# Cross-attention with layer norm, then a routed expert feed-forward

A Trainium2 kernel in raw Bass, and a series of changes to it. Each change is traced through the code, then its result is given.

The attention part runs one software pipeline, `ATTENTION.run`, on all five engines: step t works on several 128-row tiles at different stages, with unrolled steps around a loop whose body holds 8 steps. Tensor fills two PSUM banks, `turn[0]` and `turn[1]`, in the fixed order of TURNS; scalar copies each bank out; for probs, ctx and qk turns that copy is the high part of a split, and vector computes the low part. Vector writes finished rows into `row[k]`, double-buffered by batch parity, sync stores them to `out`, and gpsimd scatters them into `slots` by routed expert. A second pipeline reads `slots`, runs each expert's two matmuls and scatters the results to the output rows. Semaphore counts computed from the step number order the steps across engines; in the loop they advance with the pass.

## The inputs

The reference program's inputs, by name, type and shape:

~~~text
x: float32 [16, 512, 256]
ctx_1024: float32 [16, 1601, 256]
mask_BxSxS2_ik1: int32 [16, 512, 1601]
L0_xattn_Wq: float32 [256, 256]
L0_xattn_bq: float32 [256]
L0_xattn_Wk: float32 [256, 256]
L0_xattn_bk: float32 [256]
L0_xattn_Wv: float32 [256, 256]
L0_xattn_bv: float32 [256]
L0_xattn_ln_gamma: float32 [256]
L0_xattn_ln_beta: float32 [256]
L0_ffn_wg: float32 [256, 8]
L0_ffn_w1: float32 [8, 256, 1024]
L0_ffn_b1: float32 [8, 1024]
L0_ffn_w2: float32 [8, 1024, 256]
L0_ffn_b2: float32 [8, 256]
~~~

## The kernel

This version passes the check below. Parts that the changes do not touch are left out, as marked.

~~~python
from contextlib import ExitStack
import concourse.bass as bass
from concourse import mybir
ALU = mybir.AluOpType
ACT = mybir.ActivationFunctionType
AX = mybir.AxisListType
F32 = mybir.dt.float32
F32R = mybir.dt.float32r
BF16 = mybir.dt.bfloat16
I32 = mybir.dt.int32
U32 = mybir.dt.uint32
P = 128
NB, SQ, D = 16, 512, 256
SK = 1601
KT = D // P
QT = SQ // P
NT = NB * QT
JF = SK // P
JR = SK - JF * P
JT = JF + 1
PIECES = [(0, 4), (4, 7), (7, 10), (10, JT)]
CH = 512
NC = (SK + CH - 1) // CH
CW = 2 * ((SK + 2 * NC - 1) // (2 * NC))
SKP = NC * CW
EXPERTS, HID = 8, 1024
TOKENS = NB * SQ
CAP = TOKENS // EXPERTS
ROW = D + 4
SCALE = 1.0 / float(D) ** 0.5
EPS = 1e-5
MASKED = -1e30
NOWHERE = 65536.0
SCATTERED = [(0, 1), (2,), (3,), ()]
FIRST_STEP, LAST_STEP = -QT, NT + QT
class Pipeline:
    def __init__(self, name, first, loop_from, period, loops, last):
        self.name = name
        self.first, self.loop_from, self.period, self.loops, self.last = first, loop_from, period, loops, last
    def run(self, eng, step):
        counts = [eng.alloc_register(f"{self.name}{n}") for n in range(3)]
        for t in range(self.first, self.loop_from):
            step(At(self, t))
        with eng.Fori(0, self.loops) as it:
            for u in range(self.period):
                step(At(self, self.loop_from + u, it, counts))
        for t in range(self.loop_from + self.loops * self.period, self.last + 1):
            step(At(self, t))
class At:
    def __init__(self, pipe, t, it=None, counts=()):
        self.pipe, self.t, self.it, self.counts = pipe, t, it, counts
        self.batch, self.quarter = t // QT, t % QT
# ... lines 53 to 59 left out
    def count(self, f):
        v = self.value(f)
        assert not isinstance(v, int) or v > 0, "a wait for nothing"
        return v
    def ahead(self, eng, *fs):
        counts = [self.count(f) for f in fs]
        for n, v in enumerate(counts):
            if not isinstance(v, int):
                eng.reg_mov(self.counts[n], v)
                counts[n] = self.counts[n]
        return counts
ATTENTION = Pipeline("attention", FIRST_STEP, 2 * QT, 2 * QT, NB // 2 - 2, LAST_STEP)
def tile_ok(t):
    return 0 <= t < NT
def batch_ok(b):
    return 0 <= b < NB
def turn_groups(t):
# ... lines 77 to 105 left out
SETUP_TURNS = [("setup", 0, n) for n in range(3)]
SPLIT_KINDS = ("probs", "ctx", "qk")
TURNS = SETUP_TURNS + [g for t in range(FIRST_STEP, LAST_STEP + 1) for g in turn_groups(t)]
TURN_NO = {g: n for n, g in enumerate(TURNS)}
SPLITS = {g: n for n, g in enumerate(g for g in TURNS if g[0] in SPLIT_KINDS)}
SETUP_SMALL = [("setup", 0)]
READ_BY_ACT = ("logits",)
SMALLS = SETUP_SMALL + [g for t in range(FIRST_STEP, LAST_STEP + 1) for g in small_groups(t)]
SMALL_NO = {g: n for n, g in enumerate(SMALLS)}
SMALL_READ = {g: n for n, g in enumerate(g for g in SMALLS if g[0] not in READ_BY_ACT)}
def nth(table, group, t0, per=1):
    kind, of, *rest = group
    def f(t):
        shift = (t - t0) // per
        return table[(kind, of + shift, *rest)] + 1
    return f
def attention(nc, dram, keep):
    with ExitStack() as ctx:
        def sb(name, shape, dt=F32):
            return ctx.enter_context(nc.sbuf_tensor(name, shape, dt))
        def sem(name):
            return ctx.enter_context(nc.semaphore(name))
# ... lines 128 to 204 left out
        scores = ctx.enter_context(nc.psum_tensor("scores", [P, NC, CH], F32))
        turn = [ctx.enter_context(nc.psum_tensor(f"turn{n}", [P, CH], F32)) for n in range(2)]
        outp = ctx.enter_context(nc.psum_tensor("outp", [P, CH], F32))
        small = ctx.enter_context(nc.psum_tensor("small", [P, CH], F32))
        S = {}
        for name in ("consts weights_in bcast_in blank_set blanks_out "
                     "turn_full turn_evac turn_low small_full small_read logits_read setup_done "
                     "x_in ctx_in0 ctx_in1 ctx_in2 ctx_in3 mask_in xres_in0 xres_in1 xres_in2 xres_in3 "
                     "scores_full mask_ready max_raw max_full max_neg exp_done sum_inv "
                     "out_full attn_ready ctx_hi_done ctx_lo_done xres_beta "
                     "value_set bn1_set mv1_set var1 rstd1 scaled_set x1_done bn2_set mv2_set var2 rstd2 xn2_done "
                     "bnx_set mvx_set varx rstdx xnorm_done "
                     "best_set below_set gates_done tied_set pick_set onehot_done added_set count_set countb_set "
                     "placed_set place_set base_set over_set part_set slot_ready gsum_set gate_done token_set token_next "
                     "store0 store1 scatter0 scatter1").split():
            S[name] = sem(name)
        MET = (S["consts"], 14)
        store_done = [S["store0"], S["store1"]]
        scatter_done = [S["scatter0"], S["scatter1"]]
        ctx_in_done = [S[f"ctx_in{n}"] for n in range(QT)]
        xres_in = [S[f"xres_in{n}"] for n in range(4)]
        x_v = dram["x"].rearrange("b (i p) d -> b p i d", p=P)
        ctx_v = dram["ctx"]
        mask_v = dram["mask"].rearrange("b (i p) k -> (b i) p k", p=P)
        x_t = dram["x"].rearrange("b (i p) d -> (b i) p d", p=P)
        out_t = dram["out"].rearrange("b (i p) d -> (b i) p d", p=P)
        slots = dram["slots"]
        def piece_keys(q):
            j0, j1 = PIECES[q]
            return slice(j0 * P, min(j1 * P, SK))
        def piece_in(at, eng):
            loads = 2 if at.quarter == QT - 1 else 1
            eng.wait_ge(ctx_in_done[at.quarter], at.count(lambda t: 16 * loads * (t // QT + 2)))
        block = ctx.enter_context(nc.Block())
        @block.sync
        def _(sp):
# ... lines 241 to 257 left out
            def step(at):
                t, b, r = at.t, at.batch, at.quarter
                if tile_ok(t - 3):
                    count, = at.ahead(sp, lambda t: t - 2)
                    sp.wait_ge(*MET)
                    sp.wait_ge(S["x1_done"], count)
                    sp.dma_start(out_t[at.value(lambda t: t - 3)],
                                 row[(t - 3) // QT % 2][:, (t - 3) % QT, 0:D]).then_inc(store_done[(t - 3) // QT % 2], 16)
                if tile_ok(t + 1):
                    if tile_ok(t):
                        count, = at.ahead(sp, lambda t: t + 1)
                        sp.wait_ge(*MET)
                        sp.wait_ge(S["mask_ready"], count)
                    sp.dma_start(mask_in[:], mask_v[at.value(lambda t: t + 1)]).then_inc(S["mask_in"], 16)
                if tile_ok(t):
                    if tile_ok(t - 4):
                        count, = at.ahead(sp, lambda t: t - 3)
                        sp.wait_ge(*MET)
                        sp.wait_ge(S["x1_done"], count)
                    sp.dma_start(xres[t % 4][:], x_t[at.value(lambda t: t)]).then_inc(xres_in[t % 4], 16)
                if t == -1:
                    sp.wait_ge(S["blank_set"], 3)
                    sp.dma_start(slots.rearrange("(p n) w -> p n w", p=P),
                                 blank[:].unsqueeze(1).broadcast_to([P, TOKENS // P, ROW])) \
                        .then_inc(S["blanks_out"], 16)
                nb, q = (t - 2) // QT + 2, (t - 2) % QT
                if 0 < nb < NB:
                    turn_full, ctx_hi_done, ctx_lo_done = at.ahead(sp, nth(TURN_NO, ("ctx", nb - 1, 2 * q + 1), t, QT),
                        lambda t: t + QT - 1,
                        lambda t: t + QT - 1)
                    sp.wait_ge(*MET)
                    sp.wait_ge(S["turn_full"], turn_full)
                    sp.wait_ge(S["ctx_hi_done"], ctx_hi_done)
                    sp.wait_ge(S["ctx_lo_done"], ctx_lo_done)
                    load_piece(at.value(lambda t: (t - 2) // QT + 2), q)
                if 0 < b + 2 < NB and r == 3:
                    count, = at.ahead(sp, nth(TURN_NO, ("xn", b + 1, 1), t, QT))
                    sp.wait_ge(*MET)
                    sp.wait_ge(S["turn_full"], count)
                    sp.dma_start(xb[:], x_v[at.value(lambda t: t // QT + 2)]).then_inc(S["x_in"], 16)
            ATTENTION.run(sp, step)
            for n in range(2):
                sp.wait_ge(store_done[n], 16 * NT // 2)
                sp.wait_ge(scatter_done[n], 16 * NT // 2)
        @block.gpsimd
        def _(pool):
            g = nc.gpsimd
            g.memset(ident[:], 0.0).then_inc(S["consts"], 1)
            g.memset(tri[:], 0.0).then_inc(S["consts"], 1)
            g.memset(ones[:], 1.0).then_inc(S["consts"], 1)
            g.memset(halves[:], -0.5).then_inc(S["consts"], 1)
            for n in range(2):
                g.memset(mask_add[n][:, SK:SKP], MASKED).then_inc(S["consts"], 1)
                for part in (ctxT_hi[n], ctxT_lo[n]):
                    g.memset(part[:, :, SK:SKP].bitcast(F32), 0.0).then_inc(S["consts"], 1)
            g.iota(rank[:], pattern=[[0, QT], [-1, EXPERTS]], base=EXPERTS, channel_multiplier=0,
                   allow_small_or_imprecise_dtypes=True).then_inc(S["consts"], 1)
            g.iota(token[:], pattern=[[P, QT]], base=0, channel_multiplier=1,
                   allow_small_or_imprecise_dtypes=True).then_inc(S["consts"], 1)
            pool.wait_ge(S["consts"], 12)
            g.affine_select(out=ident[:], in_=ident[:], compare_op=ALU.not_equal, fill=1.0, base=0,
                            pattern=[[-1, P]], channel_multiplier=1).then_inc(S["consts"], 1)
# ... lines 320 to 323 left out
            g.memset(countb[:], 0.0).then_inc(S["blank_set"], 1)
            pool.wait_ge(S["bcast_in"], 48)
            def low_part(at, b, r):
                j0, j1 = PIECES[r]
                full = min(j1, JF)
                par = b % 2
                pool.wait_ge(S["ctx_hi_done"], at.count(lambda t: t + QT + 1))
                last = g.tensor_tensor(out=ctx_lo[par][:, j0:full, :], in0=ctx_in[:, j0:full, :],
                                       in1=ctx_hi[par][:, j0:full, :].bitcast(F32), op=ALU.subtract)
                if j1 == JT:
                    last = g.tensor_tensor(out=ctx_lo[par][0:JR, JF, :], in0=ctx_in[0:JR, JF, :],
                                           in1=ctx_hi[par][0:JR, JF, :].bitcast(F32), op=ALU.subtract)
                last.then_inc(S["ctx_lo_done"], 1)
            def step(at):
                t, b, r = at.t, at.batch, at.quarter
                if tile_ok(t - 3):
                    pool.wait_ge(S["var2"], at.count(lambda t: t - 2))
                    k = (t - 3) // QT % 2
                    g.tensor_tensor(out=row[k][:, (t - 3) % QT, D + 1:D + 2], in0=ve2[:], in1=halves[:, 0:1],
                                    op=ALU.pow).then_inc(S["rstd2"], 1)
                if tile_ok(t - 2):
                    pool.wait_ge(S["var1"], at.count(lambda t: t - 1))
                    g.tensor_tensor(out=rstd1[:], in0=ve1[:], in1=halves[:, 0:1], op=ALU.pow).then_inc(S["rstd1"], 1)
                if batch_ok(b + 1) and r == 0:
                    pool.wait_ge(S["varx"], at.count(lambda t: t // QT + 2))
                    g.tensor_tensor(out=rstdx[:], in0=vex[:], in1=halves[:], op=ALU.pow).then_inc(S["rstdx"], 1)
                if batch_ok(b - 2):
                    k = b % 2
                    if r == 0:
                        slot_ready, gate_done, token_set = at.ahead(
                            pool, lambda t: t // QT - 1, lambda t: t // QT - 1, lambda t: t // QT - 1)
                        pool.wait_ge(*MET)
                        pool.wait_ge(S["slot_ready"], slot_ready)
                        pool.wait_ge(S["gate_done"], gate_done)
                        pool.wait_ge(S["token_set"], token_set)
                    if t == 2 * QT:
                        pool.wait_ge(S["blanks_out"], 16)
                    for i in range(QT) if b - 2 == NB - 1 else SCATTERED[r]:
                        g.indirect_dma_start(
                            out=slots, out_offset=bass.IndirectOffsetOnAxis(ap=slot[k][:, i:i + 1], axis=0),
                            in_=row[k][:, i, :], in_offset=None, bounds_check=TOKENS - 1, oob_is_err=False) \
                            .then_inc(scatter_done[k], 16)
                if batch_ok(b + 1):
                    low_part(at, b + 1, r)
                if tile_ok(t - 1):
                    pool.wait_ge(xres_in[(t - 1) % 4], at.count(lambda t: 16 * ((t - 1) // 4 + 1)))
                    g.tensor_tensor(out=xres[(t - 1) % 4][:], in0=xres[(t - 1) % 4][:], in1=beta_all[:],
                                    op=ALU.add).then_inc(S["xres_beta"], 1)
            ATTENTION.run(pool, step)
        @block.scalar
        def _(act):
            a = nc.scalar
            def evac(at, group, t0, per, out, in_, **kw):
                act.wait_ge(S["turn_full"], at.count(nth(TURN_NO, group, t0, per)))
                a.activation(out, in_, kw.pop("func", ACT.Copy), **kw).then_inc(S["turn_evac"], 1)
            def ctx_high(at, i):
                par = (at.batch + 1) % 2
                g = ("ctx", at.batch + 1, i)
                keys = piece_keys(i // 2)
                evac(at, g, at.t, QT, ctxT_hi[par][:, i % 2, keys], turn[TURN_NO[g] % 2][:, 0:keys.stop - keys.start])
            for n, dst in enumerate((wq_t, wk_t, mqk)):
                act.wait_ge(S["turn_full"], n + 1)
                a.activation(dst[:].rearrange("p k n -> p (k n)"), turn[n % 2][:], ACT.Copy).then_inc(S["turn_evac"], 1)
            def step(at):
                t, b, r = at.t, at.batch, at.quarter
                if tile_ok(t - 1):
                    for c in range(NC):
                        g = ("probs", t - 1, c)
                        bank = turn[TURN_NO[g] % 2]
                        if c < NC - 1:
                            dst, src = probsT_hi[:, 4 * c:4 * c + 4, :].rearrange("p j q -> p (j q)"), bank[:]
                        else:
                            dst, src = probsT_hi[0:JR, JF, :], bank[0:JR, 0:P]
                        evac(at, g, t, 1, dst, src)
                if tile_ok(t - 2):
                    g = ("attn", t - 2, 0)
                    evac(at, g, t, 1, attnT[:].rearrange("p k q -> p (k q)"), turn[TURN_NO[g] % 2][:, 0:KT * P])
                if tile_ok(t):
                    act.wait_ge(S["max_neg"], at.count(lambda t: t + 1))
                    a.activation(probs[:], probs[:], ACT.Exp, bias=negmax[:, t % 2:t % 2 + 1], scale=SCALE,
                                 accum_out=rowsum[:, t % 2:t % 2 + 1]).then_inc(S["exp_done"], 1)
                if batch_ok(b + 1):
                    par = (b + 1) % 2
                    ctx_high(at, 2 * r)
                    piece_in(at, act)
                    j0, j1 = PIECES[r]
                    full = min(j1, JF)
                    last = a.activation(ctx_hi[par][:, j0:full, :], ctx_in[:, j0:full, :], ACT.Copy)
                    if j1 == JT:
                        last = a.activation(ctx_hi[par][0:JR, JF, :], ctx_in[0:JR, JF, :], ACT.Copy)
                    last.then_inc(S["ctx_hi_done"], 1)
                if tile_ok(t - 3):
                    g = ("xn2", t - 3, 0)
                    evac(at, g, t, 1, xn2T[:].rearrange("p k q -> p (k q)"), turn[TURN_NO[g] % 2][:, 0:KT * P])
                if batch_ok(b + 1):
                    ctx_high(at, 2 * r + 1)
# ... lines 420 to 424 left out
                if tile_ok(t - 3):
                    act.wait_ge(S["small_full"], at.count(nth(SMALL_NO, ("logits", t - 3), t)))
                    if (t - 3) % QT == 0 and t - 3 > 0:
                        act.wait_ge(S["below_set"], at.count(lambda t: (t - 3) // QT))
# ... lines 429 to 446 left out
        def _(dve):
            v = nc.vector
            TT, TS, STT = v.tensor_tensor, v.tensor_scalar, v.scalar_tensor_tensor
# ... lines 450 to 462 left out
            def low(at, group, t0, per, out, psum, hi, bias=None):
                dve.wait_ge(S["turn_evac"], at.count(nth(TURN_NO, group, t0, per)))
                if bias is None:
                    ins = TT(out=out, in0=psum, in1=hi.bitcast(F32), op=ALU.subtract)
# ... lines 467 to 488 left out
            def step(at):
                t, b, r = at.t, at.batch, at.quarter
                if tile_ok(t - 1):
                    dve.wait_ge(S["exp_done"], at.count(lambda t: t))
                    v.reciprocal(rsum[:, (t - 1) % 2:(t - 1) % 2 + 1], rowsum[:, (t - 1) % 2:(t - 1) % 2 + 1]) \
                        .then_inc(S["sum_inv"], 1)
                    probs_low(at, 0)
                if tile_ok(t - 3):
                    k, i = (t - 3) // QT % 2, (t - 3) % QT
                    x1 = row[k][:, i, 0:D]
                    dve.wait_ge(S["rstd1"], at.count(lambda t: t - 2))
                    dve.wait_ge(S["xres_beta"], at.count(lambda t: t - 2))
                    dve.wait_ge(S["scaled_set"], at.count(lambda t: t - 2))
                    if i == 0 and (t - 3) // QT >= 2:
                        dve.wait_ge(store_done[k], at.count(lambda t: 16 * QT * ((t - 3) // QT // 2)))
                        dve.wait_ge(scatter_done[k], at.count(lambda t: 16 * QT * ((t - 3) // QT // 2)))
                    STT(out=x1, in0=scaled[:], scalar=rstd1[:], in1=xres[(t - 3) % 4][:],
                        op0=ALU.mult, op1=ALU.add).then_inc(S["x1_done"], 1)
                if tile_ok(t - 1):
                    probs_low(at, 1)
                if tile_ok(t - 3):
                    dve.wait_ge(S["x1_done"], at.count(lambda t: t - 2))
                    v.bn_stats(bn2[:], x1).then_inc(S["bn2_set"], 1)
                if tile_ok(t - 1):
                    probs_low(at, 2)
                if tile_ok(t - 3):
                    bn2_set, = at.ahead(dve, lambda t: t - 2)
                    dve.wait_ge(*MET)
                    dve.wait_ge(S["bn2_set"], bn2_set)
                    v.bn_aggr(mv2[:], bn2[:]).then_inc(S["mv2_set"], 1)
                if tile_ok(t - 1):
                    probs_low(at, 3)
                if tile_ok(t - 3):
                    dve.wait_ge(S["mv2_set"], at.count(lambda t: t - 2))
                    v.tensor_scalar_add(ve2[:], mv2[:, 1:2], EPS).then_inc(S["var2"], 1)
                    v.tensor_copy(row[k][:, i, D:D + 1], mv2[:, 0:1])
                if tile_ok(t):
                    o = t % 2
                    scores_full, mask_ready = at.ahead(dve, lambda t: t + 1,
                        lambda t: t + 1)
                    dve.wait_ge(*MET)
                    dve.wait_ge(S["scores_full"], scores_full)
                    dve.wait_ge(S["mask_ready"], mask_ready)
                    v.tensor_tensor_reduce(out=probs[:].rearrange("p (c w) -> p c w", c=NC), in0=scores[:, :, 0:CW],
                                           in1=mask_add[o][:].rearrange("p (c w) -> p c w", c=NC), scale=1.0,
                                           scalar=-3e38, op0=ALU.add, op1=ALU.max,
                                           accum_out=rowmax[:, o:o + 1]).then_inc(S["max_raw"], 1)
                    kb = kb16[b % 2][:, r:r + 1]
                    dve.wait_ge(S["max_raw"], at.count(lambda t: t + 1))
                    STT(out=fullmax[:, o:o + 1], in0=rowmax[:, o:o + 1], scalar=SCALE, in1=kb,
                        op0=ALU.mult, op1=ALU.add).then_inc(S["max_full"], 1)
                    dve.wait_ge(S["max_full"], at.count(lambda t: t + 1))
                    TT(out=negmax[:, o:o + 1], in0=kb, in1=fullmax[:, o:o + 1], op=ALU.subtract) \
                        .then_inc(S["max_neg"], 1)
                if tile_ok(t - 3):
                    k, i = (t - 3) // QT % 2, (t - 3) % QT
                    if tile_ok(t - 4):
                        dve.wait_ge(S["turn_full"], at.count(nth(TURN_NO, ("xn2", t - 4, 0), t)))
                    dve.wait_ge(S["rstd2"], at.count(lambda t: t - 2))
                    TS(xn2[:], row[k][:, i, 0:D], mv2[:, 0:1], row[k][:, i, D + 1:D + 2], ALU.subtract, ALU.mult) \
                        .then_inc(S["xn2_done"], 1)
                if tile_ok(t + 1):
                    mask_prep(at)
                if batch_ok(b + 1):
                    ctx_low(at, 2 * r)
                if tile_ok(t - 2):
                    dve.wait_ge(S["small_full"], at.count(nth(SMALL_NO, ("value", t - 2), t)))
                    TT(out=value[:], in0=small[:, D:2 * D], in1=bv_all[:], op=ALU.add).then_inc(S["small_read"], 1)
                    dve.wait_ge(S["small_read"], at.count(nth(SMALL_READ, ("value", t - 2), t)))
                    v.bn_stats(bn1[:], value[:]).then_inc(S["bn1_set"], 1)
                    count, = at.ahead(dve, lambda t: t - 1)
                    dve.wait_ge(*MET)
                    dve.wait_ge(S["bn1_set"], count)
                    v.bn_aggr(mv1[:], bn1[:]).then_inc(S["mv1_set"], 1)
# ... lines 563 to 566 left out
                if batch_ok(b + 1):
                    ctx_low(at, 2 * r + 1)
                    par = (b + 1) % 2
                    if r == 0:
# ... lines 571 to 574 left out
                        count, = at.ahead(dve, lambda t: t // QT + 2)
                        dve.wait_ge(*MET)
                        dve.wait_ge(S["bnx_set"], count)
                        for i in range(QT):
# ... lines 579 to 588 left out
                if batch_ok(b + 1):
                    if r == 2:
                        for m in range(KT):
                            g = ("qk", b + 1, m)
                            low(at, g, t, QT, qkT_lo[par][:, m, :], turn[TURN_NO[g] % 2][:], qkT_hi[par][:, m, :],
                                bias=qbias[:, m:m + 1])
                        dve.wait_ge(S["small_full"], at.count(nth(SMALL_NO, ("keybias", b + 1), t, QT)))
                        TS(kb16[par][:], small[:, 16:16 + QT], bqk[:], SCALE, ALU.add, ALU.mult) \
                            .then_inc(S["small_read"], 1)
# ... lines 598 to 602 left out
            def router(at):
# ... lines 604 to 616 left out
                if at.batch - 1 > 0:
                    dve.wait_ge(S["token_next"], at.count(lambda t: t // QT - 1))
                v.tensor_copy(row[k][:, :, D + 3], token[:]).then_inc(S["token_set"], 1)
                dve.wait_ge(S["token_set"], at.count(nbatch))
                v.tensor_scalar_add(token[:], token[:], float(SQ)).then_inc(S["token_next"], 1)
            def places(at):
                k = (at.batch - 1) % 2
                dve.wait_ge(S["small_full"], at.count(nth(SMALL_NO, ("places", at.batch - 1), at.t, QT)))
                TT(out=placed[:], in0=small[:, 32:32 + QT * EXPERTS].rearrange("p (i e) -> p i e", e=EXPERTS),
                   in1=onehot[:], op=ALU.mult).then_inc(S["small_read"], 1)
                v.tensor_reduce(added[:], onehot[:].rearrange("p i e -> p e i"), AX.X, ALU.add) \
                    .then_inc(S["added_set"], 1)
                dve.wait_ge(S["small_read"], at.count(nth(SMALL_READ, ("places", at.batch - 1), at.t, QT)))
                v.tensor_reduce(place[:], placed[:], AX.X, ALU.add).then_inc(S["place_set"], 1)
                dve.wait_ge(S["added_set"], at.count(nbatch))
# ... lines 632 to 640 left out
                dve.wait_ge(S["part_set"], at.count(nbatch))
                TT(out=slot[k][:], in0=slotf[:], in1=over[:], op=ALU.add).then_inc(S["slot_ready"], 1)
                dve.wait_ge(S["gates_done"], at.count(nbatch))
                v.tensor_reduce(gsum[:], gates[:], AX.X, ALU.add).then_inc(S["gsum_set"], 1)
                dve.wait_ge(S["gsum_set"], at.count(nbatch))
                v.reciprocal(row[k][:, :, D + 2], gsum[:]).then_inc(S["gate_done"], 1)
            ATTENTION.run(dve, step)
        @block.tensor
        def _(pe):
            mm = nc.tensor.matmul
            def turn_bank(at, group, t0, per):
# ... lines 652 to 660 left out
                else:
                    pe.wait_ge(S["turn_evac"], at.count(shifted(lambda g: TURN_NO[g] + 1)))
                return turn[n % 2]
            def small_free(at, group, t0, per=1):
                before = SMALLS[SMALL_NO[group] - 1]
                def prior(t):
                    g = SMALLS[nth(SMALL_NO, group, t0, per)(t) - 2]
                    assert g[0] == before[0]
                    return g[1] + 1 if g[0] in READ_BY_ACT else SMALL_READ[g] + 1
                pe.wait_ge(S["logits_read" if before[0] in READ_BY_ACT else "small_read"], at.count(prior))
            def three(out, w_hi, w_lo, m_hi, m_lo, first, last):
                mm(out, w_hi, m_hi, start=first, stop=False)
# ... lines 673 to 676 left out
            for n, w in enumerate((wq, wk)):
                for k in range(KT):
                    for m in range(KT):
                        last = nc.tensor.transpose(turn[n][:, k * D + m * P:k * D + m * P + P],
                                                   w[:, m, k * P:k * P + P], ident[:])
                last.then_inc(S["turn_full"], 1)
            pe.wait_ge(S["turn_evac"], 2)
            for m in range(KT):
                for k in range(KT):
                    last = mm(turn[0][:, m * D:m * D + D], wq_t[:, k, m * P:m * P + P], wk_t[:, k, :],
                              start=(k == 0), stop=(k == KT - 1))
            last.then_inc(S["turn_full"], 1)
            pe.wait_ge(S["setup_done"], 1)
            for w, vec, at0 in ((wk_t, bq, 0), (wq_t, bk, KT)):
# ... lines 691 to 698 left out
            def score_chunk(at, c):
                t, b, r = at.t, at.batch, at.quarter
                par = b % 2
                if c == 0:
                    if tile_ok(t - 1):
                        pe.wait_ge(S["max_raw"], at.count(lambda t: t))
                    if r == 0:
                        pe.wait_ge(S["turn_low"], at.count(nth(SPLITS, ("qk", b, 1), t, QT)))
                if r == 0 and c == NC - 1:
                    pe.wait_ge(S["turn_low"], at.count(nth(SPLITS, ("ctx", b, 2 * c + 1), t, QT)))
                sl = slice(c * CW, c * CW + CW)
                q = slice(r * P, r * P + P)
# ... lines 711 to 715 left out
            def probs_turn(at, c):
# ... lines 717 to 720 left out
                for j in range(4 * c, min(4 * c + 4, JT)):
                    n = P if j < JF else JR
                    o = (j - 4 * c) * P
                    last = nc.tensor.transpose(bank[0:n, o:o + P], probs[:, j * P:j * P + n], ident[:])
                last.then_inc(S["turn_full"], 1)
            def attend(at, j0, j1):
                t = at.t
# ... lines 728 to 733 left out
                for j in range(j0, j1):
                    n = P if j < JF else JR
                    if j % 4 == 0:
                        pe.wait_ge(S["turn_low"], at.count(nth(SPLITS, ("probs", t - 1, j // 4), t)))
                    last = three(outp[:, 0:D], probsT_hi[0:n, j, :], probsT_lo[0:n, j, :],
                                 ctx_hi[par][0:n, j, :], ctx_lo[par][0:n, j, :], j == 0, j == JT - 1)
                if j1 == JT:
                    last.then_inc(S["out_full"], 1)
            def ctx_turn(at, i):
                bank = turn_bank(at, ("ctx", at.batch + 1, i), at.t, QT)
                k, (j0, j1) = i % 2, PIECES[i // 2]
                for j in range(j0, j1):
                    n = P if j < JF else JR
                    o = (j - j0) * P
                    last = nc.tensor.transpose(bank[:, o:o + n], ctx_in[0:n, j, k * P:k * P + P], ident[0:n, 0:n])
                last.then_inc(S["turn_full"], 1)
            def step(at):
                t, b, r = at.t, at.batch, at.quarter
# ... lines 752 to 758 left out
                if tile_ok(t - 2):
                    pe.wait_ge(S["attn_ready"], at.count(lambda t: t - 1))
                    bank = turn_bank(at, ("attn", t - 2, 0), t, 1)
                    for k in range(KT):
                        last = nc.tensor.transpose(bank[:, k * P:k * P + P], attn[:, k * P:k * P + P], ident[:])
                    last.then_inc(S["turn_full"], 1)
                if tile_ok(t - 1):
                    attend(at, 4, 6)
# ... lines 767 to 771 left out
                if tile_ok(t - 2):
                    pe.wait_ge(S["turn_evac"], at.count(nth(TURN_NO, ("attn", t - 2, 0), t)))
                    small_free(at, ("value", t - 2), t)
                    for k in range(KT):
                        last = mm(small[:, D:2 * D], attnT[:, k, :], wv[:, k, :], start=(k == 0), stop=(k == KT - 1))
                    last.then_inc(S["small_full"], 1)
                if tile_ok(t - 3):
                    pe.wait_ge(S["xn2_done"], at.count(lambda t: t - 2))
                    bank = turn_bank(at, ("xn2", t - 3, 0), t, 1)
                    for k in range(KT):
                        last = nc.tensor.transpose(bank[:, k * P:k * P + P], xn2[:, k * P:k * P + P], ident[:])
                    last.then_inc(S["turn_full"], 1)
                if tile_ok(t - 1):
                    attend(at, 8, 10)
# ... lines 786 to 789 left out
                if tile_ok(t - 3):
                    pe.wait_ge(S["turn_evac"], at.count(nth(TURN_NO, ("xn2", t - 3, 0), t)))
                    small_free(at, ("logits", t - 3), t)
                    for k in range(KT):
# ... lines 794 to 832 left out
LAG = 2
HB = HID // P
SG = 512
GROUPS = CAP // SG
ST = SG // P
UNITS = EXPERTS * GROUPS * HB
PER = GROUPS * HB
EXPERT_PIPE = Pipeline("experts", -HB, PER, PER, EXPERTS - 2, UNITS + LAG + 1)
def experts(nc, dram, keep):
    with ExitStack() as ctx:
        def sb(name, shape, dt=F32):
            return ctx.enter_context(nc.sbuf_tensor(name, shape, dt))
        def sem(name):
            return ctx.enter_context(nc.semaphore(name))
# ... lines 847 to 867 left out
        hps = [ctx.enter_context(nc.psum_tensor(f"hps{n}", [P, SG], F32)) for n in range(2)]
        xps = [ctx.enter_context(nc.psum_tensor(f"xps{n}", [P, SG], F32)) for n in range(KT)]
        acc = [ctx.enter_context(nc.psum_tensor(f"acc{n}", [P, SG], F32)) for n in range(ST)]
        S = {}
# ... lines 872 to 875 left out
        MET = (S["b1_in"], 16)
# ... lines 877 to 888 left out
        def _(sp):
            def load(at, dst, src, arrived, used, e_of):
                if e_of(at.t) > 0:
                    count, = at.ahead(sp, lambda n: HB * e_of(n))
                    sp.wait_ge(*MET)
                    sp.wait_ge(used, count)
                sp.dma_start(dst[:], src[at.value(e_of)]).then_inc(arrived, 16)
            def load_rows(at, g_of):
                g = g_of(at.t)
                if g >= 2:
                    count, = at.ahead(sp, lambda n: ST * (g_of(n) - 1))
                    sp.wait_ge(*MET)
                    sp.wait_ge(S["base_set"], count)
                sp.dma_start(rows[g % 2][:], slots_v[at.value(g_of)]).then_inc(rows_in[g % 2], 16)
            def step(at):
                n = at.t
                g, hb = n // HB, n % HB
                if n == -HB:
                    load_rows(at, lambda n: 0)
                    sp.dma_start(b1_in[:], dram["b1"].rearrange("e (h p) -> (e h) p", p=P)).then_inc(S["b1_in"], 16)
                    load(at, w1_in, w1_v, S["w1_arrived"], S["w1_lo_set"], lambda n: 0)
                    load(at, w2_in, w2_v, S["w2_arrived"], S["w2_lo_set"], lambda n: 0)
                    sp.dma_start(b2_all[:], dram["b2"].partition_broadcast(P)).then_inc(S["b2_in"], 16)
                new_expert = n >= 0 and n // PER + 1 < EXPERTS
                if new_expert and n % PER == 0:
                    load(at, w1_in, w1_v, S["w1_arrived"], S["w1_lo_set"], lambda n: n // PER + 1)
                if hb == 2 and group_ok(g + 2):
                    load_rows(at, lambda n: n // HB + 2)
                if new_expert and n % PER == LAG:
                    load(at, w2_in, w2_v, S["w2_arrived"], S["w2_lo_set"], lambda n: n // PER + 1)
            EXPERT_PIPE.run(sp, step)
            for n in range(2):
                sp.wait_ge(out_done[n], 16 * ST * EXPERTS * GROUPS // 2)
        @block.gpsimd
        def _(pool):
            g_ = nc.gpsimd
            def step(at):
                n = at.t
                grp, hb = n // HB, n % HB
                if refresh_ok(n):
                    blk = slice(hb * P, hb * P + P)
                    pool.wait_ge(S["w1_hi_set"], at.count(refreshed))
                    g_.tensor_tensor(out=w1_lo[:, :, blk], in0=w1_in[:, :, blk], in1=w1_hi[:, :, blk].bitcast(F32),
                                     op=ALU.subtract).then_inc(S["w1_lo_set"], 1)
                if refresh_ok(n - LAG):
                    b2 = (n - LAG) % HB
                    pool.wait_ge(S["w2_hi_set"], at.count(lambda n: refreshed(n - LAG)))
                    g_.tensor_tensor(out=w2_lo[:, b2, :], in0=w2_in[:, b2, :], in1=w2_hi[:, b2, :].bitcast(F32),
                                     op=ALU.subtract).then_inc(S["w2_lo_set"], 1)
                if group_ok(grp - 1) and hb in (LAG, LAG + 1):
                    k = (grp - 1) % 2
                    for s in ((0, 1), (2, 3))[hb - LAG]:
                        count, = at.ahead(pool, lambda n: ST * (n // HB - 1) + s + 1)
                        pool.wait_ge(*MET)
                        pool.wait_ge(S["result_set"], count)
                        g_.indirect_dma_start(
                            out=out_rows, out_offset=bass.IndirectOffsetOnAxis(ap=token_of[k][:, s:s + 1], axis=0),
                            in_=result[k][:, s, :], in_offset=None, bounds_check=TOKENS - 1, oob_is_err=False) \
                            .then_inc(out_done[k], 16)
            EXPERT_PIPE.run(pool, step)
        @block.scalar
        def _(act):
            a = nc.scalar
            def step(at):
                n = at.t
                grp, hb = n // HB, n % HB
                if group_ok(grp + 1) and hb >= HB - KT:
                    k = hb - (HB - KT)
                    act.wait_ge(S["x_turned"], at.count(lambda n: KT * (n // HB + 1) + k + 1))
                    a.activation(xT_hi[(grp + 1) % 2][:, k, :], xps[k][:], ACT.Copy).then_inc(S["x_hi"], 1)
                if unit_ok(n):
                    act.wait_ge(S["hid_set"], at.count(lambda n: n + 1))
                    a.activation(hid_hi[n % 4][:], hid[n % 4][:], ACT.Copy).then_inc(S["hid_hi_set"], 1)
                if refresh_ok(n):
                    blk = slice(hb * P, hb * P + P)
                    act.wait_ge(S["w1_arrived"], at.count(lambda n: 16 * (n // PER + 2)))
                    if n >= 0:
                        act.wait_ge(S["hid_full"], at.count(lambda n: n + 1))
                    a.activation(w1_hi[:, :, blk], w1_in[:, :, blk], ACT.Copy).then_inc(S["w1_hi_set"], 1)
                if refresh_ok(n - LAG):
                    b2 = (n - LAG) % HB
                    act.wait_ge(S["w2_arrived"], at.count(lambda n: 16 * ((n - LAG) // PER + 2)))
                    if n - LAG >= 0:
                        act.wait_ge(S["hid_used"], at.count(lambda n: n - LAG + 1))
                    a.activation(w2_hi[:, b2, :], w2_in[:, b2, :], ACT.Copy).then_inc(S["w2_hi_set"], 1)
            EXPERT_PIPE.run(act, step)
        @block.vector
        def _(dve):
            v = nc.vector
            TT, TS, STT = v.tensor_tensor, v.tensor_scalar, v.scalar_tensor_tensor
# ... lines 979 to 1034 left out
        def _(pe):
            mm = nc.tensor.matmul
            def three(out, w_hi, w_lo, m_hi, m_lo, first, last):
                mm(out, w_hi, m_hi, start=first, stop=False)
                mm(out, w_hi, m_lo, start=False, stop=False)
                return mm(out, w_lo, m_hi, start=False, stop=last)
            pe.wait_ge(S["b1_in"], 16)
            nc.tensor.transpose(xps[0][:, 0:EXPERTS * HB], b1_in[:], ident[0:EXPERTS * HB, 0:EXPERTS * HB]) \
                .then_inc(S["b1_full"], 1)
            pe.wait_ge(S["b1_set"], 1)
            def step(at):
                n = at.t
                grp, hb = n // HB, n % HB
                if unit_ok(n):
                    if hb == 0:
                        pe.wait_ge(S["x_lo"], at.count(lambda n: KT * (n // HB + 1)))
                    if grp % 2 == 0:
                        pe.wait_ge(S["w1_lo_set"], at.count(lambda n: n // PER * HB + n % HB + 1))
                    if n >= 2:
                        pe.wait_ge(S["hid_set"], at.count(lambda n: n - 1))
                    blk = slice(hb * P, hb * P + P)
                    for k in range(KT):
                        last = three(hps[n % 2][:], w1_hi[:, k, blk], w1_lo[:, k, blk],
                                     xT_hi[grp % 2][:, k, :], xT_lo[grp % 2][:, k, :], k == 0, k == KT - 1)
                    last.then_inc(S["hid_full"], 1)
                if group_ok(grp + 1) and HB - KT - 1 <= hb < HB - 1:
                    k = hb - (HB - KT - 1)
                    if k == 0:
                        pe.wait_ge(S["xn_set"], at.count(lambda n: n // HB + 2))
                        if grp >= 0:
                            pe.wait_ge(S["x_lo"], at.count(lambda n: KT * (n // HB + 1)))
                    for i in range(ST):
                        last = nc.tensor.transpose(xps[k][:, i * P:i * P + P], xn[:, i, k * P:k * P + P], ident[:])
                    last.then_inc(S["x_turned"], 1)
                u = n - LAG
                if unit_ok(u):
                    ub = u % HB
                    if u // HB % 2 == 0:
                        pe.wait_ge(S["w2_lo_set"], at.count(lambda n: (n - LAG) // PER * HB + (n - LAG) % HB + 1))
                    pe.wait_ge(S["hid_lo_set"], at.count(lambda n: n - LAG + 1))
                    for s in range(ST):
                        if ub == 0 and u >= HB:
                            pe.wait_ge(S["result_set"], at.count(lambda n: ST * ((n - LAG) // HB - 1) + s + 1))
                        q = slice(s * P, s * P + P)
                        last = three(acc[s][:, 0:D], hid_hi[u % 4][:, q], hid_lo[u % 4][:, q],
                                     w2_hi[:, ub, :], w2_lo[:, ub, :], ub == 0, ub == HB - 1)
                    last.then_inc(S["hid_used"], 1)
            EXPERT_PIPE.run(pe, step)
def build(nc, x, ctx_in, mask, wq, bq, wk, bk, wv, bv, gamma, beta, wg, w1, b1, w2, b2, out):
    dram = dict(x=x, ctx=ctx_in, mask=mask, wq=wq, bq=bq, wk=wk, bk=bk, wv=wv, bv=bv, gamma=gamma, beta=beta,
                wg=wg, w1=w1, b1=b1, w2=w2, b2=b2, out=out,
                slots=nc.dram_tensor("slots", [TOKENS, ROW], F32, kind="Internal").ap())
    with nc.sbuf_tensor("ident", [P, P], F32) as ident:
# ... lines 1088 to 1090 left out
_INS = ["x", "ctx_1024", "mask_BxSxS2_ik1", "L0_xattn_Wq", "L0_xattn_bq", "L0_xattn_Wk", "L0_xattn_bk",
        "L0_xattn_Wv", "L0_xattn_bv", "L0_xattn_ln_gamma", "L0_xattn_ln_beta", "L0_ffn_wg", "L0_ffn_w1",
        "L0_ffn_b1", "L0_ffn_w2", "L0_ffn_b2"]
def kernel(**inputs):
# ... lines 1095 to 1099 left out
    for name in _INS:
        a = _np.ascontiguousarray(inputs[name])
        arrays[f"in_{name}"] = a
        args.append(nc.dram_tensor(f"in_{name}", a.shape, mybir.dt.from_np(a.dtype), kind="ExternalInput").ap())
    out = nc.dram_tensor("out", (NB, SQ, D), F32, kind="ExternalOutput").ap()
# ... lines 1105 to 1108 left out
~~~

## The check

Each version is built for the chip and then run in the instruction-level simulator with its race detector on. The run must end, and the outputs must be finite and agree with the reference within bounds. A version can fail by a data race (a PSUM bank conflict among them), a semaphore race, a deadlock, NaN or inf, wrong values, a read of memory that it has not written, or a refusal by the build. The simulator fills memory that was never written with NaN and refuses most reads of bytes that still belong to an earlier tile.

## Change 1, to the kernel above

~~~diff
--- before.py
+++ after.py
@@ -31,7 +31,6 @@
 EPS = 1e-5
 MASKED = -1e30
 NOWHERE = 65536.0
-SCATTERED = [(0, 1), (2,), (3,), ()]
 FIRST_STEP, LAST_STEP = -QT, NT + QT
 class Pipeline:
     def __init__(self, name, first, loop_from, period, loops, last):
@@ -347,18 +346,18 @@
                 if batch_ok(b + 1) and r == 0:
                     pool.wait_ge(S["varx"], at.count(lambda t: t // QT + 2))
                     g.tensor_tensor(out=rstdx[:], in0=vex[:], in1=halves[:], op=ALU.pow).then_inc(S["rstdx"], 1)
-                if batch_ok(b - 2):
+                if batch_ok(b - 2) and r == 0:
                     k = b % 2
-                    if r == 0:
-                        slot_ready, gate_done, token_set = at.ahead(
-                            pool, lambda t: t // QT - 1, lambda t: t // QT - 1, lambda t: t // QT - 1)
-                        pool.wait_ge(*MET)
-                        pool.wait_ge(S["slot_ready"], slot_ready)
-                        pool.wait_ge(S["gate_done"], gate_done)
-                        pool.wait_ge(S["token_set"], token_set)
-                    if t == 2 * QT:
+                    slot_ready, gate_done, token_set = at.ahead(pool, lambda t: t // QT - 1,
+                        lambda t: t // QT - 1,
+                        lambda t: t // QT - 1)
+                    pool.wait_ge(*MET)
+                    pool.wait_ge(S["slot_ready"], slot_ready)
+                    pool.wait_ge(S["gate_done"], gate_done)
+                    pool.wait_ge(S["token_set"], token_set)
+                    if b == 2:
                         pool.wait_ge(S["blanks_out"], 16)
-                    for i in range(QT) if b - 2 == NB - 1 else SCATTERED[r]:
+                    for i in range(QT):
                         g.indirect_dma_start(
                             out=slots, out_offset=bass.IndirectOffsetOnAxis(ap=slot[k][:, i:i + 1], axis=0),
                             in_=row[k][:, i, :], in_offset=None, bounds_check=TOKENS - 1, oob_is_err=False) \
~~~

The change makes gpsimd issue all four row scatters of batch b - 2 in the first quarter of batch b, instead of spreading them by SCATTERED. Two things are to be checked: whether the waits on slot_ready, gate_done and token_set at r == 0 cover everything in row[k] and slot[k] that the four scatters read, and whether vector's counts on scatter_done[k] still match the scatters issued.

Each scatter reads `row[k][:, i, :]` and column i of `slot[k]`. Vector writes `slot[k][:]`, `row[k][:, :, D + 2]` and `row[k][:, :, D + 3]` in one instruction each, for all four tiles, and the awaited count b - 1 includes batch b - 2. The other columns of that batch's last tile, 4b - 5, belong to step 4b - 2, where vector also awaits rstd2. Gpsimd's step 4b first awaits var2 at 4b - 2, an increment two steps later in vector's strict FIFO queue. Step 68, the only one with b = 17, issues exactly what it issued before. All that the four scatters read is covered.

Every scatter adds 16, so a batch still adds 64 to `scatter_done[k]`. At tile 0 of batch B vector awaits 64 * (B // 2), one 64 for each earlier batch of that parity. That write is in step 4B + 3, and batch B - 2 is now scattered in step 4B. Sync's closing 512 is eight batches of 64. With r == 0, `if b == 2` selects t = 8, as `t == 2 * QT` did.

Verdict: it passes the check.

Result: the version passed the check.

## Change 2, to the kernel above

~~~diff
--- before.py
+++ after.py
@@ -31,7 +31,6 @@
 EPS = 1e-5
 MASKED = -1e30
 NOWHERE = 65536.0
-SCATTERED = [(0, 1), (2,), (3,), ()]
 FIRST_STEP, LAST_STEP = -QT, NT + QT
 class Pipeline:
     def __init__(self, name, first, loop_from, period, loops, last):
@@ -216,11 +215,11 @@
                      "bnx_set mvx_set varx rstdx xnorm_done "
                      "best_set below_set gates_done tied_set pick_set onehot_done added_set count_set countb_set "
                      "placed_set place_set base_set over_set part_set slot_ready gsum_set gate_done token_set token_next "
-                     "store0 store1 scatter0 scatter1").split():
+                     "store0 store1 scatter0 scatter1 scatter2 scatter3").split():
             S[name] = sem(name)
         MET = (S["consts"], 14)
         store_done = [S["store0"], S["store1"]]
-        scatter_done = [S["scatter0"], S["scatter1"]]
+        scatter_done = [S[f"scatter{n}"] for n in range(QT)]
         ctx_in_done = [S[f"ctx_in{n}"] for n in range(QT)]
         xres_in = [S[f"xres_in{n}"] for n in range(4)]
         x_v = dram["x"].rearrange("b (i p) d -> b p i d", p=P)
@@ -298,7 +297,8 @@
             ATTENTION.run(sp, step)
             for n in range(2):
                 sp.wait_ge(store_done[n], 16 * NT // 2)
-                sp.wait_ge(scatter_done[n], 16 * NT // 2)
+            for i in range(QT):
+                sp.wait_ge(scatter_done[i], 16 * NB)
         @block.gpsimd
         def _(pool):
             g = nc.gpsimd
@@ -358,11 +358,11 @@
                         pool.wait_ge(S["token_set"], token_set)
                     if t == 2 * QT:
                         pool.wait_ge(S["blanks_out"], 16)
-                    for i in range(QT) if b - 2 == NB - 1 else SCATTERED[r]:
+                    for i in range(QT) if b - 2 == NB - 1 else [r]:
                         g.indirect_dma_start(
                             out=slots, out_offset=bass.IndirectOffsetOnAxis(ap=slot[k][:, i:i + 1], axis=0),
                             in_=row[k][:, i, :], in_offset=None, bounds_check=TOKENS - 1, oob_is_err=False) \
-                            .then_inc(scatter_done[k], 16)
+                            .then_inc(scatter_done[i], 16)
                 if batch_ok(b + 1):
                     low_part(at, b + 1, r)
                 if tile_ok(t - 1):
@@ -499,9 +499,10 @@
                     dve.wait_ge(S["rstd1"], at.count(lambda t: t - 2))
                     dve.wait_ge(S["xres_beta"], at.count(lambda t: t - 2))
                     dve.wait_ge(S["scaled_set"], at.count(lambda t: t - 2))
-                    if i == 0 and (t - 3) // QT >= 2:
-                        dve.wait_ge(store_done[k], at.count(lambda t: 16 * QT * ((t - 3) // QT // 2)))
-                        dve.wait_ge(scatter_done[k], at.count(lambda t: 16 * QT * ((t - 3) // QT // 2)))
+                    if (t - 3) // QT >= 2:
+                        dve.wait_ge(scatter_done[i], at.count(lambda t: 16 * ((t - 3) // QT - 1)))
+                        if i == 0:
+                            dve.wait_ge(store_done[k], at.count(lambda t: 16 * QT * ((t - 3) // QT // 2)))
                     STT(out=x1, in0=scaled[:], scalar=rstd1[:], in1=xres[(t - 3) % 4][:],
                         op0=ALU.mult, op1=ALU.add).then_inc(S["x1_done"], 1)
                 if tile_ok(t - 1):
~~~

The change issues one row scatter per quarter and counts scatters on four semaphores, one per tile index i, instead of two by batch parity. Two things are to be checked: whether scatter_done[i] reaches exactly the counts that vector and sync await, and whether every x1 write into row[k], in each pass of the loop and outside it, follows the scatter that last read that tile.

Gpsimd scatters tile i = r of batch b - 2 in step 4b + i, and all four tiles of the last batch in step 68. Each `scatter_done[i]` therefore receives 16 from each of 16 batches, which is sync's `16 * NB`. For batch B vector awaits 16 * (B - 1), the scatters of batches 0 to B - 2. The totals and the formula agree.

`if (t - 3) // QT >= 2:` is a Python test, made once when the loop body is built with t = 8 to 15. For t = 8, 9 and 10 the batch is 1, so no `scatter_done` wait is emitted for i = 1, 2 and 3 there. The second pass runs that same code as steps 16, 17 and 18, which write batch 3 into `row[1]`.

Step 16 overwrites tile 1 of `row[1]`. Its last reader is batch 1's scatter, the second on `scatter_done[1]`, issued in gpsimd's step 13. Vector's only earlier wait there, in step 12, covers the first. By the Trainium skill's page "DMA: Bandwidth & Descriptors", the completion semaphore shows a DMA finished, and nothing else that vector awaits here covers that scatter, so the write races that read.

Verdict: it fails with a data race.

Result: the version failed with a data race.

~~~text
RaceCondition: Single-core race (core 0)
WRITE(row1) without proper synchronization with prior op READ(row1) that updates scatter1 to 32, but this WRITE only waited on scatter1 >= 16. The prior op is SDMA packets on SWDGE queue 0 (qPoolDynamic) engines 0,1,2,3,4,5,6,7,8,9,10,11,12,13,14,15 (#5 on engine 0).
Prior Instruction I-866 :  PL DMACopy out=[dt.float32@slots_set:[[260, 8192], [1, 260]]] in=[dt.float32@row1_set+260:[[1040, 128], [1, 260]], dt.uint32@slot1_set+1:[[4, 128], [1, 1]], R[Pool_val_8191_864]] queue=qPoolDynamic mode=Copy oob_is_err=False cce_op=AluOpType.bypass single_packet=False ant_dge_precooked=False  update:S[scatter1]+=16
[cut]
~~~

## Change 3, on top of change 1

~~~diff
--- before.py
+++ after.py
@@ -335,17 +335,17 @@
                 last.then_inc(S["ctx_lo_done"], 1)
             def step(at):
                 t, b, r = at.t, at.batch, at.quarter
-                if tile_ok(t - 3):
-                    pool.wait_ge(S["var2"], at.count(lambda t: t - 2))
-                    k = (t - 3) // QT % 2
-                    g.tensor_tensor(out=row[k][:, (t - 3) % QT, D + 1:D + 2], in0=ve2[:], in1=halves[:, 0:1],
-                                    op=ALU.pow).then_inc(S["rstd2"], 1)
                 if tile_ok(t - 2):
                     pool.wait_ge(S["var1"], at.count(lambda t: t - 1))
                     g.tensor_tensor(out=rstd1[:], in0=ve1[:], in1=halves[:, 0:1], op=ALU.pow).then_inc(S["rstd1"], 1)
                 if batch_ok(b + 1) and r == 0:
                     pool.wait_ge(S["varx"], at.count(lambda t: t // QT + 2))
                     g.tensor_tensor(out=rstdx[:], in0=vex[:], in1=halves[:], op=ALU.pow).then_inc(S["rstdx"], 1)
+                if tile_ok(t - 2):
+                    pool.wait_ge(S["var2"], at.count(lambda t: t - 1))
+                    k = (t - 2) // QT % 2
+                    g.tensor_tensor(out=row[k][:, (t - 2) % QT, D + 1:D + 2], in0=ve2[:], in1=halves[:, 0:1],
+                                    op=ALU.pow).then_inc(S["rstd2"], 1)
                 if batch_ok(b - 2) and r == 0:
                     k = b % 2
                     slot_ready, gate_done, token_set = at.ahead(pool, lambda t: t // QT - 1,
~~~

The change moves gpsimd's rstd2 computation one step earlier, so that step t handles tile t - 2 after rstd1 and rstdx. Two things are to be checked: whether vector can reach the var2 increment for tile t - 2 without anything gpsimd issues after the moved wait, and whether the write to column D + 1 of row[k] follows the scatter that last read that tile.

After the moved wait and the rstd2 operation it guards, gpsimd's step t issues only scatters, low_part and the xres_beta add. Vector increments var2 for tile t - 2 in its step t + 1. Before that it awaits rstd1 at t - 1, which gpsimd's step t supplies ahead of the moved wait, as it does rstdx. The xres_beta count t - 1 comes from gpsimd's step t - 1. The scatter_done wait arises for tile 0 of batch B, when t = 4B + 2, and the version it starts from issues those scatters in step 4B. Step t's low_part serves batch b + 1, while attend in step t + 1 serves tile t of batch b. Sync's step t + 1 awaits ctx_lo_done at t + 4, reached by gpsimd's step t - 1. No circle forms.

Column D + 1 is written after var2 of the same tile. In vector, x1_done, bn2_set and mv2_set chain that increment behind the x1 write. Tile 0 of batch B awaits `scatter_done[k]` at 64 * (B // 2), which includes all of batch B - 2's scatters; tiles 1 to 3 come later. The column write follows its last reader.

Verdict: it passes the check.

Result: the version passed the check.

## Change 4, to the kernel above

~~~diff
--- before.py
+++ after.py
@@ -357,7 +357,7 @@
                         pool.wait_ge(S["gate_done"], gate_done)
                         pool.wait_ge(S["token_set"], token_set)
                     if t == 2 * QT:
-                        pool.wait_ge(S["blanks_out"], 16)
+                        pool.wait_ge(S["blanks_out"], 2 * QT * 16)
                     for i in range(QT) if b - 2 == NB - 1 else SCATTERED[r]:
                         g.indirect_dma_start(
                             out=slots, out_offset=bass.IndirectOffsetOnAxis(ap=slot[k][:, i:i + 1], axis=0),
@@ -395,6 +395,8 @@
                         else:
                             dst, src = probsT_hi[0:JR, JF, :], bank[0:JR, 0:P]
                         evac(at, g, t, 1, dst, src)
+                if batch_ok(b + 1):
+                    ctx_high(at, 2 * r)
                 if tile_ok(t - 2):
                     g = ("attn", t - 2, 0)
                     evac(at, g, t, 1, attnT[:].rearrange("p k q -> p (k q)"), turn[TURN_NO[g] % 2][:, 0:KT * P])
@@ -404,7 +406,6 @@
                                  accum_out=rowsum[:, t % 2:t % 2 + 1]).then_inc(S["exp_done"], 1)
                 if batch_ok(b + 1):
                     par = (b + 1) % 2
-                    ctx_high(at, 2 * r)
                     piece_in(at, act)
                     j0, j1 = PIECES[r]
                     full = min(j1, JF)
~~~

The change raises the count gpsimd awaits on blanks_out from 16 to 2 * QT * 16, and moves scalar's first ctx_high of each step ahead of the attn evacuation. Two things are to be checked: whether scalar's evacuations still follow the order in which tensor fills the turn banks and turn_evac counts them, and whether the increments of blanks_out reach the awaited count.

Each evac adds one to `turn_evac`, so a count of TURN_NO + 1 marks a given turn only if scalar evacuates in turn order. In the kernel above scalar's attn evacuation is the last one before `ctx_high(at, 2 * r)`; call these turns n and n + 1. They lie in different banks, and tensor fills both before its value matmul.

Now scalar takes n + 1 first. At step 2, the first with an attn turn, the probs evacuations leave `turn_evac` at n. `ctx_high` awaits `turn_full` at n + 2, copies its bank and raises `turn_evac` to n + 1. Tensor awaits exactly n + 1 for ("attn", t - 2, 0), passes, and reads `attnT[:, k, :]`, which scalar has yet to write. That is a data race.

`blanks_out` is incremented by one DMA, under `if t == -1:`, by 16. The awaited 2 * QT * 16 is 128, so gpsimd would stop there for good. That wait stands in step 8, behind var2 for tile 5, so step 2's race on `attnT` is met first.

Verdict: it fails with a data race.

Result: the version failed with a data race.

~~~text
RaceCondition: Single-core race (core 0)
READ(attnT) without proper synchronization with prior op WRITE(attnT) which is Activation instruction #41, but this READ is only synchronized with Activation instructions through #40.
Prior Instruction I-1120 : ACT Activation wait:S[turn_full]>=30 out=[dt.float32@attnT_set:[[256, 128], [1, 256]]] in=[dt.float32@turn1_set:[[512, 128], [1, 256]], 0, 1, 0] func=ActivationFunctionType.Copy  update:S[turn_evac]++1
Current Instruction I-4068 :  PE Matmult wait:S[small_read]>=2 out=[dt.float32@small_set+256:[[512, 128], [1, 256]]] in=[dt.float32@wv_set:[[512, 128], [1, 256]], dt.float32@attnT_set:[[256, 128], [1, 128]]] start_tensor_calc=True stop_tensor_calc=False tile_size=(128, 128) tile_position=(0, 0) 
~~~
